# A change to a kernel

A Trainium2 kernel in raw Bass. Each change is traced through the code before it is run; then its result is given, and at the end why.

## The kernel

This version passes the check below. Parts that the changes do not touch are left out, as marked.

~~~python
from contextlib import ExitStack
import concourse.bass as bass
from concourse import mybir
ALU = mybir.AluOpType
ACT = mybir.ActivationFunctionType
AX = mybir.AxisListType
F32 = mybir.dt.float32
F32R = mybir.dt.float32r
BF16 = mybir.dt.bfloat16
P = 128
EPS = 1e-5
MASKED = -1e30
LANES = 3
LB = 8
LC = LB * P
HALF = LC // 2
GB = 4
GC = GB * P
# ... lines 19 to 21 left out
I, F, G, O = range(4)
# ... lines 23 to 154 left out
def wait_if(eng, sem, value):
    if not (isinstance(value, int) and value <= 0):
        eng.wait_ge(sem, value)
def gnn_stack(nc, x_sbd, adj, adjT, Wg0, bg0, Wg1, bg1, WihT, WhhT, bih, bhh, Wqkv, W1T, b1, g1, be1,
              W2T, b2, g2, be2, W3, bias3, out_tbd):
    B = x_sbd.shape[1]
    UNITS = B // LB
    GROUPS = B // GB
# ... lines 163 to 169 left out
    def units_of(lane):
        return (UNITS - lane + LANES - 1) // LANES
    def cycles(order, do):
        for at, (what, n, unit) in enumerate(order):
            do(at, what, n, unit, unit % LANES, unit // LANES)
    def groups(eng, order, do, pairs=2):
        for head in range(2 * pairs):
            for what, part, late in order:
                if head >= late:
                    do(what, part, head - late, (head - late) % 2)
        with eng.Fori(pairs, GROUPS // 2) as i:
            for head in range(2):
                for what, part, late in order:
                    do(what, part, i * 2 + (head - late), (head - late) % 2)
        for head in range(GROUPS, GROUPS + max(late for _, _, late in order)):
            for what, part, late in order:
                if late > head - GROUPS:
                    do(what, part, head - late, (head - late) % 2)
    def late_groups(eng, order, do):
        def head_of(head, at):
            for what, part, late in order:
                if not isinstance(head, int) or 0 <= head - late < GROUPS:
                    do(what, part, head - late, (at - late) % 4)
        warm = 8
        for head in range(warm):
            head_of(head, head)
        with eng.Fori(warm // 4, GROUPS // 4) as i:
            for at in range(4):
                head_of(i * 4 + at, at)
        for head in range(GROUPS, GROUPS + max(late for _, _, late in order)):
            head_of(head, head)
    ctx = ExitStack()
    with ctx:
        def sb(name, cols, dt=F32):
            return ctx.enter_context(nc.sbuf_tensor(name, [P, cols], dt))
        def sem(name):
            return ctx.enter_context(nc.semaphore(name))
        def lane_sems(name):
            return [sem(f"{name}_{s}") for s in range(LANES)]
# ... lines 209 to 212 left out
        banks = ctx.enter_context(nc.psum_tensor("banks", [P, 8, 512], F32))
        xs_all = sb("x_all", B * P)
        consts = sb("consts", 1024)
        mask = sb("mask", GC, BF16)
        ident_bf = sb("ident_bf", P, BF16)
        HOME = {("aggregate", 0): 7, ("attend", 0): 4, ("attend", 1): 4, ("attend", 2): 4, ("attend", 3): 4,
                ("back", 0): 4, ("first", 0): 6, ("first", 1): 5, ("keys", 0): 6, ("probT", 0): 4, ("probT", 1): 4,
                ("probT", 2): 6, ("probT", 3): 5, ("queries", 0): 7, ("turn", 0): 7, ("values", 0): 5}
        def home(what, part=0):
            return banks[:, HOME[(what, part)], :]
        class Area:
            def __init__(self, whole, at=0):
                self.whole, self.at = whole, at
            def take(self, cols):
                self.at += cols
                assert self.at <= self.whole.shape[1], (self.at, self.whole.shape)
                return self.whole[:, self.at - cols:self.at]
        def pair(pool, cols):
            return (pool.take(cols), pool.take(cols))
        def cut(hl, a, b):
# ... lines 233 to 239 stand in the diff
        bn_cols = c.take(16)
        bn_work = c.take(32)
        small = [c.take(6 * LB + 6 * LB) for _ in range(LANES)]
        maxes = c.take(GB * HEADS)
        shift_cols = c.take(2 * GB)
        hat_work = c.take(8)
        ones_sq = c.take(P)
        wqkv = sb("wqkv", 3 * P)[:, :]
        early = ExitStack()
        r = Area(early.enter_context(nc.sbuf_tensor("early_rounded", [P, LANES * 4 * LC + 2 * (7 * 4 + 1) * P + 4 * P],
                                                    F32R)))
        order = list(range(1, LANES)) + [0]
        mid_h = {lane: (pair(r, LC), pair(r, LC)) for lane in order}
        mid_r = [mid_h[lane][0] for lane in range(LANES)]
        h_r = [mid_h[lane][1] for lane in range(LANES)]
# ... lines 255 to 259 left out
        f = Area(early.enter_context(nc.sbuf_tensor("early_scratch", [P, LANES * 9 * HALF + 2 * P], F32)))
        x_in = [f.take(LC) for _ in range(LANES)]
        h_f = [f.take(LC) for _ in range(LANES)]
        gate_all = [f.take(4 * HALF) for _ in range(LANES)]
        gate_f = [[g[:, j * HALF:(j + 1) * HALF] for j in range(4)] for g in gate_all]
        cell_f = [f.take(HALF) for _ in range(LANES)]
        hs_f = [g[O] for g in gate_f]
        adjT_f, wg1_f = f.take(P), f.take(P)
        h1_f = [g[:, 0:LC] for g in gate_all]
        mid2_f = [g[:, LC:2 * LC] for g in gate_all]
        w = Area(xs_all)
# ... lines 271 to 277 left out
        CHUNK_BEHIND = {event: n for n, event in enumerate((
            ("gcn", 1, 0), ("gcn", 1, 1), ("gcn", 2, 0), ("gcn", 3, 0), ("gcn", 2, 1), ("gcn", 3, 1), ("gates",
            1, 0)))}
        def chunk(n):
            name, (hi, lo), k = CHUNKS[n]
            cols = slice(k * G4, (k + 1) * G4)
            return raw[name][:, cols], hi[:, cols], lo[:, cols]
# ... lines 285 to 295 stand in the diff
        agg_r = [pair(kept_r, GC) for _ in range(2)]
        mid = ExitStack()
        fm = Area(mid.enter_context(nc.sbuf_tensor("attention_scratch", [P, 18 * GC], F32)))
        xg, xT_f = fm.take(GC), fm.take(GC)
        q_f, k_f = fm.take(GC), fm.take(GC)
        prob = [fm.take(2 * HEADS * P) for _ in range(2)]
        probT = [fm.take(HEADS * P) for _ in range(GB)]
        vals = [fm.take(GB * HEADS * DH) for _ in range(2)]
        attT = fm.take(GC)
# ... lines 305 to 314 stand in the diff
        o_f = [f3.take(GC) for _ in range(2)]
        x2_back = [f3.take(GC) for _ in range(2)]
        hid_f = [[y3[u], y4[u]] for u in range(2)]
        late_small = f3.take(2 * 12 * 2 * GB)
        x2_away = nc.dram_tensor("x2_away", [P, B, P], F32, kind="Internal").ap()
        weights_in, lstm_weights_in, lstm_weights_lo = sem("weights_in"), sem("lstm_weights_in"), sem("lstm_weights_lo")
        mask_in, lstm_weights_hi = sem("mask_in"), sem("lstm_weights_hi")
        late_weights_in = sem("late_weights_in")
# ... lines 323 to 346 left out
        def each_batch(ap):
            return ap.unsqueeze(1).broadcast_to([P, LB // 2, P])
        def f32(ap):
            return ap.bitcast(F32)
        def by_batch(ap, n):
            return ap.rearrange("q (b t) -> q b t", b=n)
# ... lines 353 to 378 left out
        def bank(which, n):
            return banks[:, 4 * which + n, :]
# ... lines 381 to 385 left out
        def ln_statistics(dve, y, s, nb, work, base, done, negate=False):
# ... lines 387 to 390 left out
            dve.wait_ge(work, base + 1)
            nc.vector.tensor_tensor(d, st[:, :, 1], st[:, :, 4], ALU.subtract)
            nc.vector.scalar_tensor_tensor(out=m2, in0=st[:, :, 2], scalar=P * EPS, in1=st[:, :, 5],
                                           op0=ALU.add, op1=ALU.add).then_inc(work, 1)
            dve.wait_ge(work, base + 2)
            nc.vector.scalar_tensor_tensor(out=q, in0=d, scalar=0.25, in1=d, op0=ALU.mult, op1=ALU.mult)
            nc.vector.scalar_tensor_tensor(out=mean, in0=d, scalar=-0.5 if negate else 0.5, in1=st[:, :, 4],
                                           op0=ALU.mult, op1=ALU.subtract if negate else ALU.add).then_inc(work, 1)
            dve.wait_ge(work, base + 3)
            nc.vector.scalar_tensor_tensor(out=var, in0=m2, scalar=1.0 / P, in1=q,
                                           op0=ALU.mult, op1=ALU.add).then_inc(done, 1)
        def ln_moments(pool, s, nb, work, base, done):
            st, (d, m2, q, mean, var, half) = ln_cols(s, nb)
            pool.wait_ge(work, base + 1)
            nc.gpsimd.tensor_tensor(d, st[:, :, 1], st[:, :, 4], ALU.subtract)
            nc.gpsimd.tensor_tensor(m2, st[:, :, 2], st[:, :, 5], ALU.add).then_inc(work, 1)
            pool.wait_ge(work, base + 2)
            nc.gpsimd.tensor_tensor(half, d, minus_half[:, 0:nb], ALU.mult)
            nc.gpsimd.tensor_scalar(m2, m2, 1.0 / P, EPS, ALU.mult, ALU.add).then_inc(work, 1)
            pool.wait_ge(work, base + 3)
            nc.gpsimd.tensor_tensor(q, half, half, ALU.mult)
            nc.gpsimd.tensor_tensor(mean, half, st[:, :, 4], ALU.subtract).then_inc(work, 1)
            pool.wait_ge(work, base + 4)
            nc.gpsimd.tensor_tensor(var, m2, q, ALU.add).then_inc(done, 1)
# ... lines 415 to 445 left out
        adjk_made = sem("adjk_made")
        late_hi, late_lo = sem("late_hi"), sem("late_lo")
        agg_sums, agg_hi, agg_lo = sem("agg_sums"), sem("agg_hi"), sem("agg_lo")
        w1_sums, first_kept, bn1_done = half_sems("w1_sums"), half_sems("first_kept"), sem("bn1_done")
        bn_work_done, bn_var, bn_rstd = sem("bn_work_done"), sem("bn_var"), sem("bn_rstd")
        hid_kept = sem("hid_kept")
        w2_sums, z_kept, bn2_done = sem("w2_sums"), sem("z_kept"), sem("bn2_done")
# ... lines 453 to 459 stand in the diff
        def heads_of(ap):
            return ap.rearrange("q (h b j) -> q h b j", h=HEADS, b=GB // 2)
        def xcols(g, n=GC):
            if isinstance(g, int):
                return xs_all[:, g * n:(g + 1) * n]
            return xs_all[:, bass.ds(g * n, n)]
        def first_cols(m, g):
            if m == 0:
                return xcols(g)
# ... lines 469 to 474 stand in the diff
        @block.sync
        def _(sp):
            def load(dst, src, sem=weights_in):
                sp.dma_start(dst, src).then_inc(sem, 16)
            def weights_behind(unit):
                if unit == 2:
                    load(raw["ih"], WihT, lstm_weights_in)
# ... lines 482 to 484 left out
                    for turn in range(HEADS):
                        cols, at = slice(turn * P, (turn + 1) * P), turn * DH
                        load(raw["adj"][0:P - at, cols], adj[at:P, :], mask_in)
                        if turn:
# ... lines 489 to 493 left out
            load(raw["bg0"], bg0.unsqueeze(0).broadcast_to([P, P]))
            load(raw["bg1"], bg1.unsqueeze(0).broadcast_to([P, P]))
            ORDER = order_of(SP_ORDER)
            def do(at_event, what, n, unit, lane, rr):
                if what == "load":
                    wait_if(sp, norm_work[lane], rr * 5 - 3)
                    sp.dma_start(by_batch(x_in[lane], LB), x_sbd[:, batches_of(unit), :])\
                      .then_inc(x_loaded[lane], 16)
                    weights_behind(unit)
            cycles(ORDER, do)
            for lane in range(1, LANES):
# ... lines 505 to 511 stand in the diff
                sp.dma_start(bn_cols[:, 6 + j:7 + j], v.unsqueeze(1)).then_inc(late_weights_in, 16)
            def rows(g):
                return slice(g * GB, g * GB + GB) if isinstance(g, int) else bass.ds(g * GB, GB)
            def put_away(g):
                sp.wait_ge(x2_kept, g + 1)
                sp.dma_start(x2_away[:, rows(g), :], by_batch(x2_f, GB)).then_inc(x2_stored, 16)
            put_away(0)
            with sp.Fori(1, GROUPS) as g:
                put_away(g)
            def fetch(g, u):
                if isinstance(g, int) and g == 0:
                    sp.wait_ge(x2_stored, 16 * GROUPS)
                    sp.wait_ge(bn1_done, 2 * GROUPS)
                wait_if(sp, y3_made, g - 1)
                sp.dma_start(by_batch(x2_back[u], GB), x2_away[:, rows(g), :]).then_inc(x2_loaded[u], 16)
            def put(g, u):
                sp.wait_ge(out_ready, g + 1)
                sp.dma_start(out_tbd[:, rows(g), :], by_batch(o_f[u], GB)).then_inc(out_stored[u], 16)
            for g in range(6):
                fetch(g, g % 2)
            with sp.Fori(0, GROUPS // 2 - 3) as i:
# ... lines 533 to 535 left out
            for g in range(GROUPS - 6, GROUPS):
                put(g, g % 2)
            for u in range(2):
                sp.wait_ge(out_stored[u], 16 * (GROUPS // 2))
        LATE = 5 + 1 + 6
        @block.gpsimd
        def _(pool):
            nc.gpsimd.memset(ident, 0.0).then_inc(ident_zero, 1)
# ... lines 544 to 548 left out
            nc.gpsimd.affine_select(out=ident, in_=ident, compare_op=ALU.not_equal, fill=1.0, base=0,
                                    pattern=[[-1, P]], channel_multiplier=1).then_inc(ident_one, 1)
# ... lines 551 to 555 left out
            def do(at_event, what, n, unit, lane, rr):
# ... lines 557 to 560 left out
                if what == "statistics":
                    pool.wait_ge(variances[lane], rr + 1)
                    ln_rstd(lane, LB).then_inc(rstds[lane], 1)
            cycles(ORDER[:-1], do)
            do_unit = do
            def last_unit():
                cycles(ORDER[-1:], do_unit)
# ... lines 568 to 575 stand in the diff
                        pool.wait_ge(x1_kept[0], 1)
                        for lane in range(LANES):
                            pool.wait_ge(gate_sums[lane], units_of(lane) * NGATE)
                    if isinstance(g, int) and g == 2:
                        for lane in range(LANES):
                            pool.wait_ge(x1_kept[lane], units_of(lane))
                    wait_if(pool, x_turned, g)
# ... lines 583 to 590 left out
                if what == "padd":
                    pool.wait_ge(y_made, g + 1)
                    nc.gpsimd.tensor_tensor(y_f, y_f, xcols(g), ALU.add).then_inc(y_sums, 1)
# ... lines 594 to 604 left out
            def split_late_weights():
                for n, (name, (hi, lo)) in enumerate(splits2):
                    pool.wait_ge(late_hi, n + 1)
                    nc.gpsimd.tensor_tensor(lo, raw2[name], f32(hi), ALU.subtract).then_inc(late_lo, 1)
            groups(pool, [("rstd", 0, 4), ("copy", 0, 0), ("padd", 0, 3)], do, pairs=4)
# ... lines 610 to 615 left out
            def do(what, part, g, place):
                pool.wait_ge(late_var, g + 1)
                wait_if(pool, out_ready, g - 5)
                wait_if(pool, x3_kept, min(g - 1, GROUPS) if isinstance(g, int) else g - 1)
                _, _, _, mean, var, rstd = late_cols(place % 2)
                lo = GB if isinstance(g, int) and g >= GROUPS else 0
                hi = GB if isinstance(g, int) and g < 4 else 2 * GB
                nc.gpsimd.tensor_tensor(rstd[:, lo:hi], var[:, lo:hi], minus_half[:, lo:hi], ALU.pow)\
                  .then_inc(late_rstd, 1)
                pool.wait_ge(late_rstd, g + 1)
                if hi == GB:
                    nc.gpsimd.memset(shift_cols[:, (place % 2) * GB:(place % 2) * GB + GB], 0.0).then_inc(shift4, 1)
# ... lines 628 to 640 stand in the diff
                return nc.scalar.activation(dst, src, ACT.Copy)
            act.wait_ge(weights_in, 16 * NCONV)
            for name, (hi, _) in splits:
                copy(hi, raw[name]).then_inc(weights_hi, 1)
            act.wait_ge(rows_zero, 1)
            for row in (0, 32, 64):
                copy(bias0_rows[row:row + 1, :], raw["bg0"][row:row + 1, :]).then_inc(rows_hi, 1)
# ... lines 648 to 650 left out
            def weights_high(n):
                act.wait_ge(lstm_weights_in, 16 * NLSTM)
                whole, hi, _ = chunk(n)
                copy(hi, whole).then_inc(lstm_weights_hi, 1)
            ORDER = order_of(ACT_ORDER)
            def do(at_event, what, n, unit, lane, rr):
                if what == "gcn":
                    for half in range(2):
# ... lines 659 to 661 left out
                        sums = bank(bank_set(what, n, unit), (0, 2, 0, 2)[n] + half)
                        if n == 0:
                            copy(mid_r[lane][0][:, cols], sums).then_inc(gcn_hi[lane], 1)
                        elif n == 1:
                            nc.scalar.activation(h1_f[lane][:, cols], sums, ACT.Relu).then_inc(gcn_hi[lane], 1)
                        elif n == 2:
                            copy(mid2_f[lane][:, cols], sums).then_inc(gcn_hi[lane], 1)
                        else:
                            nc.scalar.activation(time_major(h_r[lane][0][:, cols]), turned(sums), ACT.Relu)\
                              .then_inc(gcn_hi[lane], 1)
                if what == "gates":
# ... lines 673 to 678 left out
                    for j, gate in enumerate(step[4]):
                        act.wait_ge(gate_sums[lane], rr * NGATE + gate_at[n] + j + 1)
                        at = (step[0] - 1) * 4 + gate
                        nc.scalar.activation(gate_f[lane][gate][:, 0:cols],
                                             bank(bank_set("lstm", n, unit), gate)[:, 0:cols],
                                             ACT.Tanh if gate == G else ACT.Sigmoid,
                                             bias=lstm_bias[:, at:at + 1]).then_inc(gates_open[lane], 1)
# ... lines 686 to 690 left out
            def with_weights(at_event, what, n, unit, lane, rr):
                do(at_event, what, n, unit, lane, rr)
# ... lines 693 to 695 left out
            def do(what, part, g, place):
                if what == "turned":
# ... lines 698 to 701 left out
                    copy(xT_f, home("turn")).then_inc(xT_kept, 1)
                    if isinstance(g, int) and g == 3:
                        act.wait_ge(late_weights_in, 16 * LATE)
                        for name, (hi, _) in splits2:
                            copy(hi, raw2[name]).then_inc(late_hi, 1)
# ... lines 707 to 714 left out
                if what == "values":
# ... lines 716 to 718 left out
                    copy(vals[place], home("values")).then_inc(v_kept, 1)
# ... lines 720 to 731 left out
                if what == "norm":
# ... lines 733 to 736 left out
                    for b in range(GB):
                        ins = nc.scalar.activation(x2_f[:, b * P:(b + 1) * P], y_f[:, b * P:(b + 1) * P], ACT.Identity,
                                                   bias=shift_cols[:, b:b + 1], scale=rstd[:, b:b + 1])
                    ins.then_inc(x2_kept, 1)
                if what == "aggregated":
# ... lines 742 to 744 left out
                    copy(agg_r[place][0], home("aggregate")).then_inc(agg_hi, 1)
                if what == "first":
                    act.wait_ge(w1_sums[part], g + 1)
                    copy(first_cols(part, g), home("first", part)).then_inc(first_kept[part], 1)
            groups(act, [("keys", 0, 1), ("exp", 0, 2), ("queries", 0, 1), ("exp", 1, 2), ("probT", 0, 2),
                          ("values", 0, 1), ("first", 0, 5), ("turned", 0, 0), ("probT", 1, 2), ("probT", 3, 2),
                          ("probT", 2, 2), ("aggregated", 0, 4), ("att", 0, 2), ("first", 1, 5), ("norm", 0, 3)], do, pairs=4)
            act.wait_ge(bn_work_done, 6)
            def hidden(i, u):
                g = i * 2 + u
                wait_if(act, w2_sums, g - 1)
                for m in range(2):
                    nc.scalar.activation(hid_f[u][m], first_cols(m, g), ACT.Relu, bias=bn_work[:, 14 + m:15 + m],
# ... lines 758 to 760 left out
            with act.Fori(1, GROUPS // 2) as i:
# ... lines 762 to 764 left out
            def do(what, part, g, place):
                if what == "scaled":
                    wait_if(act, z_turned, g)
                    nc.scalar.activation(z_f, xcols(g), ACT.Identity, bias=bn_work[:, 14:15],
                                         scale=bn_work[:, 10:11]).then_inc(z_scaled, 1)
                if what == "mixed":
                    act.wait_ge(mixed, g * GB + part + 1)
# ... lines 772 to 781 stand in the diff
                    _, _, _, _, _, rstd = late_cols(place % 2)
                    for b in range(GB):
                        at = (place % 2) * GB + b
                        ins = nc.scalar.activation(o_f[place % 2][:, b * P:(b + 1) * P],
# ... lines 786 to 793 stand in the diff
                dve.wait_ge(rows_zero, 2)
                for row in (0, 32):
                    nc.vector.memset(f32(ones_rows[row:row + 1, :]), 1.0).then_inc(rows_made, 1)
                dve.wait_ge(rows_hi, 5)
                for row, rows, whole in ((64, bias0_rows, raw["bg0"]), (32, bias1_rows, raw["bg1"]),
                                         (32, rowsum_rows, bank(0, 3)[:, 0:P])):
                    nc.vector.tensor_tensor(rows[row:row + 1, :], whole[row:row + 1, :], f32(rows[row:row + 1, :]),
                                            ALU.subtract).then_inc(rows_made, 1)
            def gate_bias():
                dve.wait_ge(lstm_weights_in, 16 * NLSTM)
                nc.vector.tensor_tensor(lstm_bias, bias_parts[:, 0:4 * SKIPS], bias_parts[:, 4 * SKIPS:8 * SKIPS],
                                        ALU.add).then_inc(consts_made, 1)
            def mask_parts():
                dve.wait_ge(mask_in, 16 * 8)
                dve.wait_ge(ident_one, 1)
                nc.vector.tensor_copy(ident_bf[:, :], ident)
                nc.vector.tensor_scalar(mask[:, :], raw["adj"], 0.0, MASKED, ALU.is_equal, ALU.mult)
            def weights_low(n):
                dve.wait_ge(lstm_weights_hi, n + 1)
                whole, hi, lo = chunk(n)
                nc.vector.tensor_tensor(lo, whole, f32(hi), ALU.subtract).then_inc(lstm_weights_lo, 1)
            bias_rows()
            ORDER = order_of(DVE_ORDER)
            def do(at_event, what, n, unit, lane, rr):
                if what == "gcn" and n in (0, 3):
                    for half in range(2):
# ... lines 820 to 822 left out
                        sums = bank(bank_set(what, n, unit), (0, 2, 0, 2)[n] + half)
                        if n == 0:
                            nc.vector.tensor_tensor(mid_r[lane][1][:, cols], sums, f32(mid_r[lane][0][:, cols]),
                                                    ALU.subtract).then_inc(gcn_lo[lane], 1)
                        else:
                            nc.vector.scalar_tensor_tensor(out=time_major(h_r[lane][1][:, cols]),
                                                           in0=turned(sums), scalar=0.0,
                                                           in1=f32(time_major(h_r[lane][0][:, cols])), op0=ALU.max,
                                                           op1=ALU.subtract).then_inc(gcn_lo[lane], 1)
                if what == "cell":
# ... lines 833 to 841 left out
                    else:
# ... lines 843 to 847 left out
                        nc.vector.tensor_tensor(cell, cell, gi, ALU.add).then_inc(cells[lane], 1)
# ... lines 849 to 863 left out
                if what == "residual":
                    for half in range(2):
                        cols = slice(half * HALF, (half + 1) * HALF)
                        dve.wait_ge(h_turned[lane], rr * 2 + half + 1)
                        nc.vector.tensor_tensor(h_f[lane][:, cols], x_in[lane][:, cols],
                                                bank(bank_set(what, n, unit), half), ALU.add)\
# ... lines 870 to 873 left out
                if what == "norm":
                    dve.wait_ge(rstds[lane], rr + 1)
                    ln_apply(xcols(unit, LC), h_f[lane], lane, LB).then_inc(x1_kept[lane], 1)
            def with_weights(at_event, what, n, unit, lane, rr):
                do(at_event, what, n, unit, lane, rr)
# ... lines 879 to 886 left out
            def hat_sums():
                dve.wait_ge(late_weights_in, 16 * LATE)
                dve.wait_ge(adjk_made, 3)
                nc.vector.tensor_tensor(nadj, nadj, ident, ALU.add)
                nc.vector.tensor_tensor(nadjT, nadjT, ident, ALU.add).then_inc(hat_work_done, 1)
                dve.wait_ge(hat_work_done, 1)
                nc.vector.tensor_reduce(out=hat_work[:, 0:1], in_=nadj, axis=AX.X, op=ALU.add)
                nc.vector.tensor_reduce(out=hat_work[:, 1:2], in_=nadjT, axis=AX.X, op=ALU.add)
                nc.vector.tensor_tensor(diag, nadj, ident, ALU.mult).then_inc(hat_work_done, 1)
                dve.wait_ge(hat_work_done, 2)
                nc.vector.tensor_reduce(out=hat_work[:, 2:3], in_=diag, axis=AX.X, op=ALU.add)
                nc.vector.tensor_tensor(hat_work[:, 3:4], hat_work[:, 0:1], hat_work[:, 1:2], ALU.add)\
# ... lines 899 to 902 left out
            def hat_scaled():
                dve.wait_ge(hat_pow, 1)
                nc.vector.tensor_scalar(diag, ident, hat_work[:, 5:6], None, ALU.mult).then_inc(hat_work_done, 1)
                nc.vector.tensor_scalar(nadjT, nadjT, hat_work[:, 5:6], None, ALU.mult).then_inc(hat_work_done, 1)
            def hat_made():
                dve.wait_ge(hat_work_done, 6)
                dve.wait_ge(hat_product, 1)
                nc.vector.tensor_tensor(raw2["hatT"], nadjT, home("aggregate")[:, 0:P], ALU.mult).then_inc(hat_turned, 1)
            def do(what, part, g, place):
                n = GB // 2 * HEADS
                score = banks[:, 0:HEADS, part * 2 * P:(part + 1) * 2 * P].rearrange("q h (b j) -> q h b j", b=GB // 2)
# ... lines 914 to 917 left out
                if what == "sub":
# ... lines 919 to 921 left out
                    nc.vector.tensor_tensor(heads_of(prob[part]), score,
                                            largest.unsqueeze(3).broadcast_to([P, HEADS, GB // 2, P]),
# ... lines 924 to 928 left out
                if what == "sum":
                    dve.wait_ge(exps[part], g + 1)
                    nc.vector.tensor_reduce(out=sums[place][:, part * n:(part + 1) * n].rearrange("q (b h) -> q h b", h=HEADS),
                                            in_=heads_of(prob[part]), axis=AX.X, op=ALU.add).then_inc(summed[part], 1)
                if what == "recip":
# ... lines 934 to 936 left out
                    nc.vector.reciprocal(rden, sums[place]).then_inc(inverted, 1)
                if what == "add":
# ... lines 939 to 941 left out
                    parts = [ap.rearrange("q (n d) -> q n d", d=DH) for ap in (y_f, home("back"))]
                    nc.vector.tensor_tensor(parts[0], parts[1], rden.unsqueeze(2).broadcast_to([P, GB * HEADS, DH]),
                                            ALU.mult).then_inc(y_made, 1)
                if what == "stats":
                    if isinstance(g, int) and g == 0:
                        for lane in range(LANES):
# ... lines 948 to 951 left out
                if what == "agg_low":
# ... lines 953 to 955 left out
                    nc.vector.tensor_tensor(agg_r[place][1], home("aggregate"), f32(agg_r[place][0]), ALU.subtract)\
                      .then_inc(agg_lo, 1)
                if what == "stats_of":
                    dve.wait_ge(first_kept[part], g + 1)
                    at = part * GROUPS * 6 + g * 6
                    dst = bn1_stats[:, at:at + 6] if isinstance(at, int) else bn1_stats[:, bass.ds(at, 6)]
                    nc.vector.bn_stats(dst, first_cols(part, g)).then_inc(bn1_done, 1)
            groups(dve, [("add", 0, 2), ("stats_of", 0, 5), ("stats_of", 1, 5), ("sum", 0, 1), ("stats", 0, 2),
                          ("sum", 1, 1), ("max", 0, 0), ("max", 1, 0), ("agg_low", 0, 3), ("recip", 0, 1),
                          ("sub", 0, 0), ("sub", 1, 0)], do, pairs=4)
            bn1_v = bn1_stats.rearrange("q (m g k) -> q m g k", m=2, k=6)
            dve.wait_ge(bn1_done, 2 * GROUPS)
# ... lines 968 to 972 left out
            nc.vector.tensor_tensor(bn_work[:, 4:6], mv[:, :, 0], bn_cols[:, 0:2], ALU.add).then_inc(bn_work_done, 1)
            nc.vector.tensor_scalar(bn_work[:, 6:8], mv[:, :, 1], EPS, None, ALU.add).then_inc(bn_var, 1)
# ... lines 975 to 984 left out
            nc.vector.tensor_tensor(bn_work[:, 14:16], bn_work[:, 16:18], bn_cols[:, 4:6], ALU.add)\
              .then_inc(bn_work_done, 1)
            def second_sums(i, u):
# ... lines 988 to 991 left out
                nc.vector.bn_stats(dst, banks[:, 4 + u, :]).then_inc(bn2_done, 1)
                nc.vector.tensor_copy(xcols(g), banks[:, 4 + u, :]).then_inc(z_kept, 1)
            with dve.Fori(0, GROUPS // 2) as i:
                for u in range(2):
                    second_sums(i, u)
            dve.wait_ge(bn2_done, GROUPS)
            nc.vector.bn_aggr(bn_work[:, 0:2], bn2_stats).then_inc(bn_work_done, 1)
            dve.wait_ge(bn_work_done, 7)
            nc.vector.tensor_tensor(bn_work[:, 4:5], bn_work[:, 0:1], bn_cols[:, 6:7], ALU.add)\
              .then_inc(bn_work_done, 1)
            nc.vector.tensor_scalar(bn_work[:, 6:7], bn_work[:, 1:2], EPS, None, ALU.add).then_inc(bn_var, 1)
# ... lines 1003 to 1006 left out
            dve.wait_ge(hid_kept, 2 * GROUPS)
# ... lines 1008 to 1010 left out
            nc.vector.scalar_tensor_tensor(out=bn_work[:, 14:15], in0=bn_work[:, 12:13], scalar=bn_work[:, 10:11],
                                           in1=bn_cols[:, 8:9], op0=ALU.mult, op1=ALU.add).then_inc(bn_work_done, 1)
            def statistics(k, third, fourth, place):
                st, d, m2, mean, var, _ = late_cols(place % 2)
# ... lines 1015 to 1019 left out
                nc.vector.scalar_tensor_tensor(out=m2, in0=st[:, :, 2], scalar=P * EPS, in1=st[:, :, 5],
                                               op0=ALU.add, op1=ALU.add).then_inc(late_work, 1)
                dve.wait_ge(late_work, k * 3 + 2)
                nc.vector.scalar_tensor_tensor(out=var, in0=d, scalar=0.25, in1=d, op0=ALU.mult, op1=ALU.mult)
                if third:
                    nc.vector.scalar_tensor_tensor(out=mean[:, 0:GB], in0=d[:, 0:GB], scalar=0.5, in1=st[:, 0:GB, 4],
                                                   op0=ALU.mult, op1=ALU.add)
# ... lines 1027 to 1031 left out
                nc.vector.tensor_tensor(var, m2, var, ALU.add).then_inc(late_var, 1)
            def add_third(g, place):
                st = late_cols(place % 2)[0]
                dve.wait_ge(z_turned, g + 1)
                wait_if(dve, late_rstd, g - 1)
                wait_if(dve, x3_kept, g - 1)
                dve.wait_ge(x2_loaded[place % 2], (g - place % 2) * 8 + 16)
                nc.vector.tensor_tensor(y3[place % 2], banks[:, 0, :], x2_back[place % 2], ALU.add)\
                  .then_inc(y3_made, 1)
                dve.wait_ge(y3_made, g + 1)
                for b in range(GB):
                    ins = nc.vector.bn_stats(st[:, b, :], y3[place % 2][:, b * P:(b + 1) * P])
# ... lines 1044 to 1052 stand in the diff
                return ins
# ... lines 1054 to 1060 stand in the diff
                                                  y3[place % 2][:, b * P:(b + 1) * P], mean[:, b:b + 1],
                                                  rstd[:, b:b + 1], ALU.subtract, ALU.mult)
                ins.then_inc(x3_kept, 1)
            def late_round(k, at):
                third = not isinstance(k, int) or k < GROUPS
                fourth = not isinstance(k, int) or k >= 4
                if fourth:
# ... lines 1068 to 1071 left out
                if not isinstance(k, int) or 1 <= k <= GROUPS:
# ... lines 1073 to 1076 left out
            with dve.Fori(2, GROUPS // 4) as i:
                for at in range(4):
                    late_round(i * 4 + at, at)
            for k in range(GROUPS, GROUPS + 4):
                late_round(k, k % 4)
        @block.tensor
        def _(pe):
            def banks_free(event):
# ... lines 1085 to 1087 left out
                lane, rr = unit % LANES, unit // LANES
# ... lines 1089 to 1102 left out
            def do(at_event, what, n, unit, lane, rr):
                banks_of = bank_set(what, n, unit)
                if what == "gcn":
                    for half in range(2):
# ... lines 1107 to 1115 left out
                        if n == 1:
                            pe.wait_ge(rows_zero, 2)
                            pe.wait_ge(rows_made, 5)
                            pe.matmul(by_batch(out, LB // 2), bias0_rows, each_batch(rowsum_rows), start=True, stop=False)
                            ins = mm3(pe, out, wg0_r, cut(mid_r[lane], half * HALF, (half + 1) * HALF), start=False)
                        else:
                            if n == 2:
                                pe.matmul(by_batch(out, LB // 2), ones_rows, each_batch(bias1_rows), start=True, stop=False)
# ... lines 1124 to 1155 left out
                if what == "residual":
                    banks_free(at_event)
                    pe.wait_ge(states[lane], rr * NSTEP + NSTEP)
                    for half in range(2):
                        for b in range(LB // 2):
                            state = batch_major(h_f[lane], half)[:, b, :]
                            ins = pe.transpose(bank(banks_of, half)[:, b * P:(b + 1) * P], state, ident)
                        ins.then_inc(h_turned[lane], 1)
            cycles(ORDER, do)
            pe.wait_ge(ones_made, 1)
            banks_free(len(ORDER))
            ATTENTION = [("aggregate", 0, 5), ("attend", 1, 3), ("attend", 0, 3), ("attend", 3, 3), ("attend", 2, 3),
                         ("first", 1, 6), ("keys", 0, 1), ("queries", 0, 1), ("back", 0, 3), ("values", 0, 1),
                         ("first", 0, 5), ("mask", 0, 1), ("probT", 0, 2), ("scores", 0, 1), ("turn", 0, 0),
                         ("probT", 1, 2), ("probT", 3, 2), ("probT", 2, 2)]
            DRAINED = {"turn": [xT_kept], "keys": [k_kept], "aggregate": [agg_lo], "queries": [q_kept], "values": [v_kept],
                       "back": [y_made], "probT": probT_kept, "first": first_kept, "attend": [att_kept] * GB}
            def bank_free(what, part, g):
                at = [v[0:2] for v in ATTENTION].index((what, part))
                behind = ATTENTION[at][2]
                for _ in range(10 * len(ATTENTION)):
# ... lines 1177 to 1183 left out
                    if isinstance(before, int) and not 0 <= before < GROUPS:
# ... lines 1185 to 1188 left out
            def do(what, part, g, place):
                if (what, part) in HOME:
                    bank_free(what, part, g)
                if what == "turn":
                    pe.wait_ge(xg_copied, g + 1)
                    for b in range(GB):
                        ins = pe.transpose(home(what)[:, b * P:(b + 1) * P], xg[:, b * P:(b + 1) * P], ident)
# ... lines 1196 to 1208 left out
                if what == "mask":
# ... lines 1210 to 1214 left out
                    for turn in range(HEADS):
                        for q in range(HEADS):
                            rows, out = slice(q * DH, (q + 1) * DH), (q + turn) % HEADS * DH
                            pe.matmul(by_batch(banks[out:out + DH, turn, :], GB), ident_bf[rows, rows],
                                      mask[rows, turn * P:(turn + 1) * P].unsqueeze(1).broadcast_to([DH, GB, P]),
                                      start=True, stop=False)
                if what == "scores":
                    pe.wait_ge(k_kept, g + 1)
                    pe.wait_ge(q_kept, g + 1)
                    for b in range(GB):
                        for h in range(HEADS):
                            rows, cols = slice(h * DH, (h + 1) * DH), slice(b * P, (b + 1) * P)
                            ins = pe.matmul(banks[:, h, cols], q_f[rows, cols], k_f[rows, cols], start=False,
                                            stop=b == GB - 1)
                    ins.then_inc(scores, 1)
                if what == "probT":
                    pe.wait_ge(exps[part // 2], g + 1)
                    for h in range(HEADS):
                        ins = pe.transpose(home(what, part)[:, h * P:(h + 1) * P],
                                           heads_of(prob[part // 2])[:, h, part % 2, :], ident)
                    ins.then_inc(prob_turned[part], 1)
                if what == "attend":
                    pe.wait_ge(v_kept, g + 1)
                    pe.wait_ge(probT_kept[part], g + 1)
                    for h in range(HEADS):
                        rows, of = slice(h * DH, (h + 1) * DH), (part * HEADS + h) * DH
                        ins = pe.matmul(banks[rows, HOME[(what, part)], part * P:(part + 1) * P],
                                        vals[place][:, of:of + DH], probT[part][:, h * P:(h + 1) * P],
                                        start=True, stop=True)
                    ins.then_inc(attended[part], 1)
                if what == "back":
                    pe.wait_ge(att_kept, g + 1)
                    for b in range(GB):
                        ins = pe.transpose(home(what)[:, b * P:(b + 1) * P], attT[:, b * P:(b + 1) * P], ident)
                    ins.then_inc(att_turned, 1)
                if what == "aggregate":
# ... lines 1251 to 1255 left out
                    for b in range(GB):
                        ins = pe.matmul(home(what)[:, b * P:(b + 1) * P], x2_f[:, b * P:(b + 1) * P], raw2["hatT"],
                                        start=True, stop=True)
                    ins.then_inc(agg_sums, 1)
                if what == "first":
# ... lines 1261 to 1263 left out
                    mm3(pe, home(what, part), cut(w1_r, part * P, (part + 1) * P), agg_r[place])\
                      .then_inc(w1_sums[part], 1)
            groups(pe, ATTENTION, do, pairs=4)
            pe.wait_ge(bn1_done, 2 * GROUPS)
            def second_layer(i, u):
                g = i * 2 + u
                wait_if(pe, z_kept, g - 1)
                for m in range(2):
                    pe.wait_ge(hid_kept, g * 2 + m + 1)
                    ins = pe.matmul(banks[:, 4 + u, :], raw2["w2"][:, m * P:(m + 1) * P], hid_f[u][m], start=m == 0,
# ... lines 1274 to 1277 left out
            with pe.Fori(1, GROUPS // 2) as i:
                for u in range(2):
                    second_layer(i, u)
            pe.wait_ge(bn2_done, GROUPS)
            pe.wait_ge(z_kept, GROUPS)
            def do(what, part, g, place):
                if what == "turn":
                    pe.wait_ge(z_scaled, g + 1)
                    wait_if(pe, y3_made, g)
# ... lines 1287 to 1313 stand in the diff
           L1_gnn_W, L2_gnn_W1, L2_gnn_b1, L2_gnn_g1, L2_gnn_be1, L2_gnn_W2, L2_gnn_b2, L2_gnn_g2, L2_gnn_be2,
           L3_gnn_W, L3_gnn_bias):
    import numpy as np
    import concourse.bacc as bacc
    from concourse.bass_utils import run_bass_kernel_spmd
    def gate_columns(a):
        return np.asarray(a).reshape(SKIPS * 4, P).T
    def halves(a):
        return np.asarray(a).reshape(2, P).T
    laid = {
# ... lines 1324 to 1333 left out
        'W3': np.asarray(L3_gnn_W).transpose(1, 0, 2).reshape(P, -1), 'bias3': L3_gnn_bias,
# ... lines 1335 to 1337 left out
    for name in _INS:
        a = np.ascontiguousarray(laid[name])
        arrays[f"in_{name}_dram"] = a
        args.append(nc.dram_tensor(f"in_{name}_dram", a.shape, mybir.dt.from_np(a.dtype), kind="ExternalInput").ap())
    shape = laid['x'].shape
    args.append(nc.dram_tensor("out_dram", shape, F32, kind="ExternalOutput").ap())
# ... lines 1344 to 1346 left out
~~~

## The check

Each version is built for the chip and then run in the instruction-level simulator with its race detector on. The run must end, and the outputs must be finite and agree with the reference within bounds. A version can fail by a data race, a semaphore race, a deadlock, NaN or inf, wrong values, a read of memory that it has not written, or a refusal by the build. The simulator fills memory that was never written with NaN and refuses most reads of bytes that still belong to an earlier tile.

## Change 1, to the kernel above

~~~diff
--- before.py
+++ after.py
@@ -233,7 +233,6 @@
             return (hl[0][:, a:b], hl[1][:, a:b])
         c = Area(consts)
         ident = c.take(P)
-        out_bias = c.take(1)
         lstm_bias = c.take(SKIPS * 4)
         bias_parts = c.take(2 * SKIPS * 4)
         minus_half = c.take(2 * LB)
@@ -285,11 +284,12 @@
         early.close()
         kept_r = Area(sb("kept_rounded", 4 * GC + 2 * 2 * P, F32R))
         w1_r = pair(kept_r, 2 * P)
-        assert kept_r.whole.shape[1] + 14 * P <= (LANES - 1) * 4 * LC
-        kept = Area(sb("kept_scratch", 14 * P + GROUPS * 18))
+        assert kept_r.whole.shape[1] + 15 * P <= (LANES - 1) * 4 * LC
+        kept = Area(sb("kept_scratch", 15 * P + GROUPS * 18))
         raw2 = {"w1": kept.take(2 * P), "w2": kept.take(2 * P), "w3": kept.take(3 * P), "hatT": kept.take(P),
                 "adjk": kept.take(3 * P)}
         nadj, nadjT, diag = kept.take(P), kept.take(P), kept.take(P)
+        out_bias = kept.take(P)
         splits2 = [("w1", w1_r)]
         bn1_stats = kept.take(GROUPS * 2 * 6)
         bn2_stats = kept.take(GROUPS * 6)
@@ -305,10 +305,11 @@
         rden, sums = fm.take(GB * HEADS), [fm.take(GB * HEADS) for _ in range(2)]
         y_f, x2_f = fm.take(GC), fm.take(GC)
         mid.close()
-        f3 = Area(sb("late_scratch", 21 * GC))
+        f3 = Area(sb("late_scratch", 24 * GC))
         first_all = sb("first_all", B * P)
         mix_f = [f3.take(GB * 3 * P) for _ in range(2)]
-        z_f, oT_f = f3.take(GC), f3.take(GC)
+        z_f = f3.take(GC)
+        rest_f = [f3.take(GC) for _ in range(4)]
         y3 = [f3.take(GC) for _ in range(2)]
         y4 = [f3.take(GC) for _ in range(2)]
         x3_f = [f3.take(GC) for _ in range(4)]
@@ -453,7 +454,8 @@
         z_scaled, z_turned, y3_made, y4_made = sem("z_scaled"), sem("z_turned"), sem("y3_made"), sem("y4_made")
         late_work, late_var, late_rstd, shift4 = sem("late_work"), sem("late_var"), sem("late_rstd"), sem("shift4")
         x3_kept, mixed, mixes_kept = sem("x3_kept"), sem("mixed"), sem("mixes_kept")
-        w3_sums, w3_kept, o_turned = sem("w3_sums"), sem("w3_kept"), sem("o_turned")
+        w3_sums, biased = sem("w3_sums"), sem("biased")
+        upper_mixed = sem("upper_mixed")
         x2_stored, x2_loaded = sem("x2_stored"), [sem(f"x2_loaded_{u}") for u in range(2)]
         out_ready, out_stored = sem("out_ready"), [sem(f"out_stored_{u}") for u in range(2)]
         NCONV, NLSTM = 5, 4
@@ -469,6 +471,9 @@
             if isinstance(g, int):
                 return first_all[:, g * GC:(g + 1) * GC]
             return first_all[:, bass.ds(g * GC, GC)]
+        NB = P // 2
+        def every_other(ap, first):
+            return ap.rearrange("q (n t) -> q n t", t=NB)[:, first:first + 3:2, :]
         def batches_of(unit):
             return slice(unit * LB, (unit + 1) * LB)
         block = ctx.enter_context(nc.Block())
@@ -505,7 +510,7 @@
                 sp.wait_ge(gate_sums[lane], units_of(lane) * NGATE)
             for dst, src in ((raw2["w1"], W1T), (raw2["w2"], W2T), (raw2["w3"], W3), (nadj, adj), (nadjT, adjT)):
                 sp.dma_start(dst, src).then_inc(late_weights_in, 16)
-            sp.dma_start(out_bias, bias3.unsqueeze(1)).then_inc(late_weights_in, 16)
+            sp.dma_start(out_bias, bias3.unsqueeze(0).broadcast_to([P, P])).then_inc(late_weights_in, 16)
             for j, v in enumerate((b1, g1, be1)):
                 sp.dma_start(bn_cols[:, 2 * j:2 * j + 2], v).then_inc(late_weights_in, 16)
             for j, v in enumerate((b2, g2, be2)):
@@ -568,8 +573,9 @@
             def mix_masks():
                 pool.wait_ge(late_weights_in, 16 * LATE)
                 for k, (comp, sign) in enumerate(((ALU.is_equal, 1), (ALU.is_gt, 1), (ALU.is_gt, -1))):
-                    nc.gpsimd.affine_select(out=raw2["adjk"][:, k * P:(k + 1) * P], in_=nadjT, compare_op=comp, fill=0.0,
-                                            base=0, pattern=[[-sign, P]], channel_multiplier=sign).then_inc(adjk_made, 1)
+                    nc.gpsimd.affine_select(out=raw2["adjk"][:, (2 - k) * P:(3 - k) * P], in_=nadjT, compare_op=comp,
+                                            fill=0.0, base=0, pattern=[[-sign, P]], channel_multiplier=sign)\
+                      .then_inc(adjk_made, 1)
             def do(what, part, g, place):
                 if what == "copy":
                     if isinstance(g, int) and g == 0:
@@ -628,13 +634,23 @@
                 else:
                     nc.gpsimd.tensor_tensor(shift_cols[:, (place % 2) * GB:(place % 2) * GB + GB],
                                             mean[:, GB:2 * GB], rstd[:, GB:2 * GB], ALU.mult).then_inc(shift4, 1)
+            def add_bias(g, place):
+                pool.wait_ge(x3_kept, g + 1)
+                wait_if(pool, y4_made, g - 3)
+                nc.gpsimd.tensor_tensor(by_batch(rest_f[place], GB), by_batch(x3_f[place], GB),
+                                        out_bias.unsqueeze(1).broadcast_to([P, GB, P]), ALU.add).then_inc(biased, 1)
             for head in range(8):
                 do("rstds", 0, head, head % 4)
+                if head:
+                    add_bias(head - 1, (head - 1) % 4)
             with pool.Fori(2, GROUPS // 4) as i:
                 for at in range(4):
                     do("rstds", 0, i * 4 + at, at)
+                    add_bias(i * 4 + (at - 1), (at - 1) % 4)
             for head in range(GROUPS, GROUPS + 4):
                 do("rstds", 0, head, head % 4)
+                if head == GROUPS:
+                    add_bias(GROUPS - 1, (GROUPS - 1) % 4)
         @block.scalar
         def _(act):
             def copy(dst, src):
@@ -772,10 +788,6 @@
                     wait_if(act, w3_sums, g - 1)
                     at = part * 3 * P
                     copy(mix_f[place % 2][:, at:at + 3 * P], banks[:, 2 + part, 0:3 * P]).then_inc(mixes_kept, 1)
-                if what == "sums":
-                    act.wait_ge(w3_sums, g + 1)
-                    wait_if(act, o_turned, g)
-                    nc.scalar.activation(oT_f, banks[:, 1, :], ACT.Identity, bias=out_bias).then_inc(w3_kept, 1)
                 if what == "norm":
                     act.wait_ge(shift4, g + 5)
                     wait_if(act, out_stored[place % 2], (g - place % 2) * 8)
@@ -786,8 +798,8 @@
                                                    y4[place % 2][:, b * P:(b + 1) * P], ACT.Identity,
                                                    bias=shift_cols[:, at:at + 1], scale=rstd[:, GB + b:GB + b + 1])
                     ins.then_inc(out_ready, 1)
-            late_groups(act, [("norm", 0, 6), ("sums", 0, 4), ("scaled", 0, 0), ("mixed", 0, 3), ("mixed", 1, 3), ("mixed", 2, 3),
-                              ("mixed", 3, 3)], do)
+            late_groups(act, [("mixed", 2, 4), ("mixed", 3, 4), ("scaled", 0, 0), ("mixed", 0, 3), ("mixed", 1, 3),
+                              ("norm", 0, 6)], do)
         @block.vector
         def _(dve):
             def bias_rows():
@@ -1044,9 +1056,11 @@
                 return ins
             def add_fourth(g, place):
                 st = late_cols(place % 2)[0]
-                dve.wait_ge(o_turned, g + 1)
+                dve.wait_ge(w3_sums, g + 1)
+                dve.wait_ge(biased, g + 1)
                 wait_if(dve, out_ready, g - 1)
-                nc.vector.tensor_tensor(y4[place % 2], banks[:, 6, :], x3_f[place], ALU.add).then_inc(y4_made, 1)
+                nc.vector.tensor_tensor(y4[place % 2], banks[:, (1, 6)[place % 2], :], rest_f[place], ALU.add)\
+                  .then_inc(y4_made, 1)
                 dve.wait_ge(y4_made, g + 1)
                 for b in range(GB):
                     ins = nc.vector.bn_stats(st[:, GB + b, :], y4[place % 2][:, b * P:(b + 1) * P])
@@ -1054,7 +1068,7 @@
             def norm_third(g, place):
                 _, _, _, mean, _, rstd = late_cols(place % 2)
                 dve.wait_ge(late_rstd, g + 1)
-                wait_if(dve, y4_made, g - 3)
+                wait_if(dve, biased, g - 3)
                 wait_if(dve, mixed, (g - 3) * GB)
                 for b in range(GB):
                     ins = nc.vector.tensor_scalar(x3_f[place][:, b * P:(b + 1) * P],
@@ -1287,27 +1301,32 @@
                     for b in range(GB):
                         ins = pe.transpose(banks[:, 0, b * P:(b + 1) * P], z_f[:, b * P:(b + 1) * P], ident)
                     ins.then_inc(z_turned, 1)
-                if what == "mix":
+                if what == "upper":
                     pe.wait_ge(x3_kept, g + 1)
                     wait_if(pe, mixes_kept, (g - 1) * GB + part + 1)
-                    pe.matmul(banks[:, 2 + part, 0:3 * P], x3_f[place][:, part * P:(part + 1) * P], raw2["adjk"],
-                              start=True, stop=True).then_inc(mixed, 1)
+                    mine = x3_f[place][0:NB, part * P:(part + 1) * P]
+                    out, table = banks[:, 2 + part, 0:3 * P], raw2["adjk"][0:NB, :]
+                    pe.matmul(out[:, 0:P], mine, table[:, 0:P], start=True, stop=False)
+                    pe.matmul(every_other(out, 2), mine, every_other(table, 2), start=False, stop=False)\
+                      .then_inc(upper_mixed, 1)
+                if what == "lower":
+                    pe.wait_ge(upper_mixed, g * GB + part + 1)
+                    mine = x3_f[place][NB:P, part * P:(part + 1) * P]
+                    out, table = banks[:, 2 + part, 0:3 * P], raw2["adjk"][NB:P, :]
+                    pe.matmul(every_other(out, 3), mine, every_other(table, 3), start=False, stop=False)
+                    pe.matmul(out[:, NB:NB + P], mine, table[:, NB:NB + P], start=False, stop=True).then_inc(mixed, 1)
                 if what == "sums":
-                    pe.wait_ge(mixes_kept, g * GB + GB)
-                    wait_if(pe, w3_kept, g)
-                    mixes = mix_f[place % 2].rearrange("q (b k t) -> q b k t", b=GB, k=3)
-                    for k in range(3):
-                        ins = pe.matmul(by_batch(banks[:, 1, :], GB), raw2["w3"][:, k * P:(k + 1) * P],
-                                        mixes[:, :, k, :], start=k == 0, stop=k == 2)
+                    wait_if(pe, y4_made, g - 1)
+                    for b in range(GB):
+                        pe.wait_ge(mixes_kept, g * GB + b + 1)
+                        mix = mix_f[place % 2][:, b * 3 * P:(b + 1) * 3 * P]
+                        for k in range(3):
+                            ins = pe.matmul(banks[:, (1, 6)[place % 2], b * P:(b + 1) * P],
+                                            mix[:, (2 - k) * P:(3 - k) * P],
+                                            raw2["w3"][:, k * P:(k + 1) * P], start=k == 0, stop=k == 2)
                     ins.then_inc(w3_sums, 1)
-                if what == "back":
-                    pe.wait_ge(w3_kept, g + 1)
-                    wait_if(pe, y4_made, g)
-                    for b in range(GB):
-                        ins = pe.transpose(banks[:, 6, b * P:(b + 1) * P], oT_f[:, b * P:(b + 1) * P], ident)
-                    ins.then_inc(o_turned, 1)
-            late_groups(pe, [("sums", 0, 4), ("mix", 0, 3), ("mix", 1, 3), ("mix", 2, 3), ("mix", 3, 3), ("back", 0, 4),
-                             ("turn", 0, 0)], do)
+            late_groups(pe, [("upper", 0, 3), ("lower", 2, 4), ("upper", 1, 3), ("lower", 3, 4), ("upper", 2, 3), ("lower", 0, 3),
+                             ("upper", 3, 3), ("lower", 1, 3), ("sums", 0, 4), ("turn", 0, 0)], do)
 _INS = ['x', 'adj', 'adjT', 'Wg0', 'bg0', 'Wg1', 'bg1', 'WihT', 'WhhT', 'bih', 'bhh', 'Wqkv', 'W1T', 'b1', 'g1', 'be1',
         'W2T', 'b2', 'g2', 'be2', 'W3', 'bias3']
 def kernel(x, adj, L0_gnn_Wg0, L0_gnn_bg0, L0_gnn_Wg1, L0_gnn_bg1, L0_gnn_Wih, L0_gnn_Whh, L0_gnn_bih, L0_gnn_bhh,
~~~

### Trace

1. The diff in order.
 - `out_bias` leaves `consts` and becomes a [P, P] block in `kept_scratch`, whose size goes 14 P to 15 P, with its assert.
 - `late_scratch` goes 21 to 24 GC; `oT_f` goes, four `rest_f` slots come.
 - Semaphores `w3_kept` and `o_turned` go, `biased` and `upper_mixed` come. `every_other` is new.
 - The bias3 DMA becomes a broadcast. `mix_masks` stores block k at 2-k.
 - Pool gains `add_bias`.
 - ACT loses "sums" and reorders; "mixed" 2 and 3 move to lag 4.
 - DVE `add_fourth` reads bank 1 or 6 plus `rest_f`; `norm_third` waits `biased`.
 - PE splits "mix" into 64-row "upper" and "lower", "sums" takes two banks, "back" goes.

2. Space. The `f3` takes are mix 6, z 1, rest 4, y3 2, y4 2, x3 4, o 2, x2_back 2 = 23 GC, plus 192 columns of `late_small`: within 24 GC. `kept_r` is 4·512+512 = 2560; with 15·128 = 1920 that is 4480 ≤ 2·4·1024 = 8192. The early phase takes 20224+14080 = 34304 columns in the same space. The late one takes 2560+1920+18·GROUPS+12288+128·B. B is not printed; at B = 128 that is 33728, below the early peak. Closes for any B up to that.

3. Does the shift put new data over live bytes? In `attention_scratch` with four heads, `x2_f` sits at about 8240–8752. `x3_f` now spans 15–19 GC = 7680–9728 and covers it. The first `x3_f` write follows `add_third`, which waits `x2_loaded`, and that fetch waited `x2_stored, 16 * GROUPS`. `hid_f` (y3, y4) ends at 15 GC = 7680, below `x2_f`, so the missing `x2_stored` wait on ACT does no harm. `first_all` starts at 24 GC, clear of the 18 GC attention area; its first write follows the x1_kept waits at Pool's g == 2 copy. `out_bias` lands in the lane 1 and 2 region that SP releases by `gate_sums`.

4. Who writes `out_bias` first? One DMA replaces one, so `LATE` = 12 still counts. Pool waits `late_weights_in, 16 * LATE` in `mix_masks`, earlier in its own stream. The bias now varies along the free dimension, and "sums" now gives nodes on partitions and features on columns, so the orientation agrees.

5. Is the block skipping exact? `affine_select` with sign 1 keeps p > i, with sign -1 keeps i > p. Storage by 64-column blocks is: 0,1 = i > p; 2,3 = p > i; 4,5 = diagonal. Rows 0–63 are nonzero only in 0,1,2,4, and "upper" writes 0:128 plus blocks 2 and 4. Rows 64–127 are nonzero in 1,2,3,5; "lower" writes blocks 3 and 5 plus columns 64:192 = 1 and 2. Slice 3:6:2 stays in six blocks. The set is exact.

6. Do the written-bits give the right sums? `start=True` on columns 0:128 clears the whole bank on the written quadrants, and M is 128, so all four. Per the Trainium skill's PSUM page, a later matmul without the flag overwrites where the bit is clear and adds where it is set. Blocks 2 and 4 overwrite, 3 and 5 overwrite, 1 and 2 add. All 384 columns that ACT copies are written.

7. Can two row tiles hit one bank at once? The PSUM page warns that row tiles may not write one bank concurrently and that software must order them. The order per head is upper0 (bank 2), lower2 (4), upper1 (3), lower3 (5), upper2 (4), lower0 (2), upper3 (5), lower1 (3). Same-bank pairs: lower waits `upper_mixed, g * GB + part + 1`, incremented by upper's last matmul, whose completion follows its first. For the reverse, upper2(g) after lower2(g-1) waits `mixes_kept, (g-1)*4+3`, which follows `mixed` from lower2(g-1). At g = 5, lower0 waits 21, reached by upper0(5) and by no earlier one. Closed by those two waits.

8. Counter order. Lowers run 2(g-1), 3(g-1), 0(g), 1(g), so `mixed` rises in (g, part) order; ACT's "mixed" entries follow the same order. Place is (at-late)%4 = g%4 for lag 3 and 4 alike.

9. "sums". Bank (1, 6)[g%2] is rewritten after `y4_made, g - 1`, so `add_fourth(g-2)` has read it. `mix_f` parity is guarded by `w3_sums, g - 1`. Mix block 2-k meets w3 block k, matching the stored masks. Each b restarts the bank after the previous b finished, so cleared bits cost nothing. The last earlier user of bank 6 ("first") ends before `bn1_done`, which PE awaited.

10. `rest_f` and `x3_f`. `add_bias(g)` waits `x3_kept, g+1` and `y4_made, g-3` (add_fourth(g-4) done); `add_fourth(g)` waits `biased, g+1`. `norm_third(g)` waits `biased, g-3` and `mixed, (g-3)*4`, covering both readers of slot g%4. In Pool's loop at = 0 gives place -1%4 = 3 and group 4i-1, correct; groups 0–6 come from the warm heads and GROUPS-1 from the tail. Pool operands are all in SBUF; `add_fourth` has one PSUM input.

11. Could the later lags lock up? `norm_third(g)`, taken at round g+1 as lines 1073 to 1076 (left out) suggest, needs lower3(g-4), PE head g. That head needs first upper0(g-3): x3_kept g-2, an earlier round. `add_fourth(k-4)` needs norm(k-6), now the end of ACT head k; before it come mixed0 and mixed1(k-3), which need PE head k with x3_kept k-2 and `mixes_kept` from mixed2(k-4), all available. norm(k-6) needs shift4 k-1, that is Pool head k-2. Pool `add_bias(k-3)` there needs norm_third(k-3). No ring appears. In the tail, lag 4 at heads GROUPS to GROUPS+3 finishes lower2, lower3 and sums.

12. Weighing. No fault is found. The riskiest new access is the 64-row "lower" matmul into the bank "upper" just wrote; `pe.wait_ge(upper_mixed, ...)` closes it. What remains is the left-out DVE round order and builder acceptance of the strided slice. The forecast is a pass.

Verdict before the run: it passes the check (chance of passing: 84 in 100).

### Result

The version passed the check. It also gave the right result on a Trainium2 chip.

## Why change 1 passed

A near version failed with a data race:

~~~text
PsumBankConflict: PSUM bank conflict (core 0): PE WRITE(banks) and the earlier PE WRITE(banks) both use PSUM bank 2, partitions 0-31, and nothing orders them: the earlier instruction is PE instruction #6592 and engine PE is only synchronized with PE instructions through #6586. PSUM collision: two Tensor Engine matmuls from different row tiles (stationary operands at SBUF partitions 0 and 64, tiling mode 64x128) write the same PSUM bank quadrant (partitions 0-127 and 0-127) without ordering. The PE array runs different row tiles of one tiling mode concurrently; on trn2 this is NRT error 1004 (PSUM_COLLISION) at 4 or more fp32 columns per matmul and silently wrong sums at 1-2 columns.
[cut]
~~~

From that version to this one (the hunks that bear on the fault; one other is left out):

~~~diff
--- before.py
+++ after.py
@@ -456,4 +456,5 @@
         x3_kept, mixed, mixes_kept = sem("x3_kept"), sem("mixed"), sem("mixes_kept")
         w3_sums, biased = sem("w3_sums"), sem("biased")
+        upper_mixed = sem("upper_mixed")
         x2_stored, x2_loaded = sem("x2_stored"), [sem(f"x2_loaded_{u}") for u in range(2)]
         out_ready, out_stored = sem("out_ready"), [sem(f"out_stored_{u}") for u in range(2)]
@@ -1307,6 +1308,8 @@
                     out, table = banks[:, 2 + part, 0:3 * P], raw2["adjk"][0:NB, :]
                     pe.matmul(out[:, 0:P], mine, table[:, 0:P], start=True, stop=False)
-                    pe.matmul(every_other(out, 2), mine, every_other(table, 2), start=False, stop=False)
+                    pe.matmul(every_other(out, 2), mine, every_other(table, 2), start=False, stop=False)\
+                      .then_inc(upper_mixed, 1)
                 if what == "lower":
+                    pe.wait_ge(upper_mixed, g * GB + part + 1)
                     mine = x3_f[place][NB:P, part * P:(part + 1) * P]
                     out, table = banks[:, 2 + part, 0:3 * P], raw2["adjk"][NB:P, :]
@@ -1323,6 +1326,6 @@
                                             raw2["w3"][:, k * P:(k + 1) * P], start=k == 0, stop=k == 2)
                     ins.then_inc(w3_sums, 1)
-            late_groups(pe, [("upper", 0, 3), ("lower", 3, 4), ("upper", 1, 3), ("lower", 0, 3), ("upper", 2, 3), ("lower", 1, 3),
-                             ("upper", 3, 3), ("lower", 2, 3), ("sums", 0, 4), ("turn", 0, 0)], do)
+            late_groups(pe, [("upper", 0, 3), ("lower", 2, 4), ("upper", 1, 3), ("lower", 3, 4), ("upper", 2, 3), ("lower", 0, 3),
+                             ("upper", 3, 3), ("lower", 1, 3), ("sums", 0, 4), ("turn", 0, 0)], do)
 _INS = ['x', 'adj', 'adjT', 'Wg0', 'bg0', 'Wg1', 'bg1', 'WihT', 'WhhT', 'bih', 'bhh', 'Wqkv', 'W1T', 'b1', 'g1', 'be1',
         'W2T', 'b2', 'g2', 'be2', 'W3', 'bias3']
~~~

The riskiest place is the split of "mix" into two matmul groups on SBUF partitions 0–63 ("upper") and 64–127 ("lower"). These are two row tiles, and both write the bank at `banks[:, 2 + part, 0:3 * P]`.

The PSUM skill page quotes AWS that different row tiles may not access one bank at the same time and that software must synchronize them. Queue order alone is therefore not enough.

What keeps it right is `.then_inc(upper_mixed, 1)` on upper's last matmul and `pe.wait_ge(upper_mixed, g * GB + part + 1)` before lower's first. The other direction, lower(g-1) before upper(g), is held by `wait_if(pe, mixes_kept, (g - 1) * GB + part + 1)`, because ACT's copy follows `mixed`.

In the printed hunks the near version lacks only the `upper_mixed` semaphore, its increment and its wait; the other printed difference reorders the PE list, and one hunk is not printed. Its message names two PE writes on bank 2, stationary operands at SBUF partitions 0 and 64, with PE synchronized only through #6586 while the earlier write is #6592. Bank 2 is part 0, so the pair is likely `("upper", 0, 3)` and `("lower", 0, 3)` of one head. The list puts lower of another part between them, but that orders nothing. Whether the old order with the wait would also pass is not run.

The trace in hindsight. Step 7 decided it: it asked about row tiles in one bank and closed both directions with the right lines. Its numbers recount: at g = 5, part 0, the wait is 5·4+0+1 = 21, first met by upper0(5). Steps 2, 3, 5, 6, 8, 9 and 10 also recount; 

Step 4 places `mix_masks` "earlier in its own stream", but its call is on left-out lines. Step 11 rests on left-out lines for DVE's round order, as it says, and it names `mixes_kept` from mixed2(k-4) where lower1(k-3) also stands behind upper3(k-3), which needs mixed3(k-4); ACT issues that copy earlier in the same head, so the conclusion stands. The pass settles the doubts on round order and on the builder accepting the strided slice; the chip run gave the right result too.

To carry over. When a full-height matmul is split by contraction rows into matmuls of one tiling mode on different row tiles that write the same PSUM bank quadrant, check that a wait or an explicit drain orders the tiles in both directions: within a group, and from one group to the next matmul of that mode on another row tile that writes that bank quadrant.
